# A change to a kernel

A Trainium2 kernel in raw Bass. Each change is traced through the code before it is run; then its result is given, and at the end why.

## The inputs

The reference program's inputs, by name, type and shape:

~~~text
L0_attn_x: float32 [16, 256, 128]
L0_attn_w_qkv: float32 [128, 384]
L0_attn_b_qkv: float32 [384]
L0_attn_w_out: float32 [128, 128]
L0_attn_b_out: float32 [128]
L0_attn_w1_rpe: float32 [1, 32]
L0_attn_b1_rpe: float32 [32]
L0_attn_w2_rpe: float32 [32, 16]
L0_attn_b2_rpe: float32 [16]
L0_ffn_router_weight: float32 [8, 128]
L0_ffn_router_bias: float32 [8]
L0_ffn_gate_up_proj: float32 [8, 128, 512]
L0_ffn_gate_up_bias: float32 [8, 512]
L0_ffn_down_proj: float32 [8, 256, 128]
L0_ffn_down_bias: float32 [8, 128]
L1_attn_qk_w: float32 [128, 256]
L1_attn_qk_b: float32 [256]
L1_attn_v_w: float32 [128, 128]
L1_attn_cproj_w: float32 [128, 128]
L1_attn_resid_gain: float32 [1, 16, 1, 1]
L1_attn_skip_gain: float32 [1, 16, 1, 1]
L1_attn_centre_gain: float32 [1, 16, 1, 1]
L1_ffn_W: float32 [128, 128]
L1_ffn_b: float32 [128]
L1_ffn_V_r: float32 [128, 32]
L1_ffn_C: float32 [128, 32]
~~~

## The kernel

This version passes the check below. Parts that the changes do not touch are left out, as marked.

~~~python
from contextlib import ExitStack
import concourse.bass as bass
from concourse import mybir
ALU = mybir.AluOpType
ACT = mybir.ActivationFunctionType
F32 = mybir.dt.float32
BF16 = mybir.dt.bfloat16
U32 = mybir.dt.uint32
I32 = mybir.dt.int32
AX = mybir.AxisListType
P = 128
B, T, D = 16, 256, 128
H, HD = 16, 8
Q4 = 4
NT = B * T // P
E, I = 8, 256
# ... lines 17 to 22 stand in the diff
EPS = 1e-5
QSCALE = float(HD) ** -0.5
NEG = -1.0e30
PARTS = 3
# ... lines 27 to 30 left out
C_EYE, C_MA, C_MB = 0, P, 2 * P
C_UT = 3 * P
C_RANK = C_UT + T + P
# ... lines 34 to 40 stand in the diff
    def __init__(self, k, J=0, period=3, count=B):
        self.k, self.J, self.period, self.count = k, J, period, count
    def n(self, d=0):
        return self.k + d + self.period * self.J
    def turn(self, d=0):
        return (self.k + d) // self.period + self.J
    def has(self, d=0):
        return 0 <= self.k + d < self.count
    def buf(self, d=0):
        return (self.k + d) % self.period
class Shared:
    pass
def build(nc, x_in, w_qkv, b_qkv, w_out, b_out, w1_rpe, b1_rpe, w2_rpe, b2_rpe, router_w, router_b,
          gu_w, gu_b, down_w, down_b, qk_w, qk_b, v_w, cproj_w, resid, skip, centre, f_w, f_b, f_v, f_c,
          consts, rel, out):
    with ExitStack() as ctx:
        def sb(name, shape, dt=F32):
            return ctx.enter_context(nc.sbuf_tensor(name, shape, dt))
        def sem(name):
            return ctx.enter_context(nc.semaphore(name))
        v = Shared()
        v.sem = sem
        v.x_in, v.w_qkv, v.b_qkv, v.w_out, v.b_out, v.w1_rpe = x_in, w_qkv, b_qkv, w_out, b_out, w1_rpe
        v.b1_rpe, v.w2_rpe, v.b2_rpe, v.router_w, v.router_b, v.gu_w = b1_rpe, w2_rpe, b2_rpe, router_w, router_b, gu_w
        v.gu_b, v.down_w, v.down_b, v.qk_w, v.qk_b, v.v_w = gu_b, down_w, down_b, qk_w, qk_b, v_w
        v.cproj_w, v.resid, v.skip, v.centre, v.f_w, v.f_b = cproj_w, resid, skip, centre, f_w, f_b
# ... lines 67 to 73 stand in the diff
        v.ks = sb("ks", [P, 3, H, T], BF16)
        v.tabB = sb("tabB", [P, H, TAB])
        v.tabA = sb("tabA", [P, H, TAB], BF16)
        v.vpad = sb("vpad", [P, 3, 8, 160])
        v.onespad = sb("onespad", [P, 4, 32])
        v.cst = sb("cst", [P, C_ALL])
# ... lines 80 to 92 left out
        v.rb = sb("rb", [1, 4 * E])
        v.ones = sb("ones", [1, P])
        v.feff = sb("feff", [P, D])
# ... lines 96 to 101 stand in the diff
        v.qkr = sb("qkr", [P, 2, T])
        v.qk3 = sb("qk3", [P, 2, PARTS, T], BF16)
        v.mx = sb("mx", [P, 3, 2, H])
        v.mres = sb("mres", [P, 2, H])
        v.m3 = sb("m3", [P, PARTS, 2, H], BF16)
        v.mT = sb("mT", [PARTS * 2 * H, P], BF16)
        v.rden = sb("rden", [P, T])
        v.on = sb("on", [P, T])
        v.yt = sb("yt", [P, T])
# ... lines 111 to 119 stand in the diff
        v.bias_f = nc.dram_tensor("bias_f", (H, REL), F32, kind="Internal")
# ... lines 121 to 128 stand in the diff
        experts(nc, v)
        middle(nc, v)
        attention(nc, v, 1)
def setup(nc, v):
    sem = v.sem
    ps, cst, x, gate, xnT, stat = v.ps, v.cst, v.x, v.gate, v.xnT, v.stat
    at = [0]
    def take(n, rows=P):
        at[0] += n
        assert at[0] <= v.scratch.shape[1]
        return v.scratch[0:rows, at[0] - n:at[0]]
# ... lines 140 to 142 left out
    wqkv, wqk = take(3 * P), take(2 * P)
    rows = take(6 * P, 1).rearrange("p (a b) -> p a b", b=P)
    rowsp = take(6 * P, 1).rearrange("p (a b) -> p a b", b=P)
    gains = take(3 * H).rearrange("p (a h) -> p a h", h=H)
# ... lines 147 to 153 stand in the diff
    rt = v.scratch[:, 0:7 * NT * E].rearrange("p (k t e) -> p k t e", k=7, e=E)
    small = v.scratch[:, 7 * NT * E:7 * NT * E + 4 * NT + 3 * E]
    eye = cst[:, C_EYE:C_EYE + P]
    flip = cst[:, C_FLIP:C_FLIP + P]
    tabs = (v.tabA[:].rearrange("p h u -> p (h u)"), v.tabB[:].rearrange("p h u -> p (h u)"))
    NB = H * TAB // 512
    c_load = sem("su_consts")
    x_load = sem("su_x")
    r_load = sem("su_rpe")
    w_load = sem("su_weights")
# ... lines 164 to 173 left out
    cleared = sem("su_cleared")
# ... lines 175 to 181 left out
    with nc.Block() as block:
        def routing(dve):
            L, cand, one1, L2, one2, both, ew = (rt[:, k] for k in range(7))
            m1, m2, rk, gap = (small[:, NT * k:NT * k + NT] for k in range(4))
            cnt, tiles, ends = (small[:, 4 * NT + E * k:4 * NT + E * k + E] for k in range(3))
            rank = cst[:, C_RANK:C_RANK + E].unsqueeze(1).broadcast_to([P, NT, E])
            steps = [0]
            def step(ins):
                ins.then_inc(ro, 1)
                steps[0] += 1
                dve.wait_ge(ro, steps[0])
# ... lines 193 to 205 left out
            nc.vector.tensor_tensor(both, one1, one2, ALU.add).then_inc(chosen, 1)
# ... lines 207 to 220 left out
            step(nc.vector.tensor_tensor(run, run, ps[:, 0, 0:NT * E].rearrange("p (t e) -> p t e", e=E), ALU.add))
            step(nc.vector.scalar_tensor_tensor(run, tiles.unsqueeze(1).broadcast_to([P, NT, E]), float(P), run,
                                                ALU.mult, ALU.add))
            for k, hot in enumerate((one1, one2)):
# ... lines 225 to 234 stand in the diff
            step(nc.vector.tensor_reduce(m2, ew, AX.X, ALU.add))
            step(nc.vector.reciprocal(v.wt[:, 0, :], m2))
            step(nc.vector.tensor_tensor(v.wt[:, 1, :], v.wt[:, 0, :], gap, ALU.mult))
        @block.sync
        def _(sp):
            for half in range(2):
                sp.dma_start(x[:, 16 * half:16 * half + 16, :],
                             v.x_in[8 * half:8 * half + 8].rearrange("b (c p) d -> p (b c) d", p=P)).then_inc(x_load, 16)
            sp.dma_start(cst[:, :], v.consts[:, :]).then_inc(c_load, 16)
# ... lines 244 to 270 left out
            for dst, src in loads:
                sp.dma_start(dst, src).then_inc(w_load, 16)
# ... lines 273 to 279 left out
            for i, src in enumerate((v.bias_r, v.bias_f)):
                sp.dma_start((v.tabA, v.tabB)[i][:], bass.AP(src, 1, [[1, P], [REL, H], [1, TAB]])).then_inc(tab_ld[i], 16)
            sp.wait_ge(eb_parts, 5)
            sp.dma_start(v.bias3_d[:].rearrange("c r n -> r c n"), b3[:]).then_inc(eb_load, 16)
# ... lines 284 to 290 stand in the diff
            nc.gpsimd.memset(v.zrow[:], 0.0).then_inc(zeroed, 1)
            for buf in range(3):
                nc.gpsimd.memset(v.qs[:, buf].bitcast(F32), 0.0).then_inc(zeroed, 1)
                nc.gpsimd.memset(v.ks[:, buf].bitcast(F32), 0.0).then_inc(zeroed, 1)
            nc.gpsimd.memset(v.vpad[:], 0.0).then_inc(zeroed, 1)
            nc.gpsimd.memset(v.onespad[:], 0.0).then_inc(zeroed, 1)
            pool.wait_ge(zeroed, 9)
            for i in range(4):
                nc.gpsimd.memset(v.onespad[:, i, 8 * i:8 * i + 8], 1.0).then_inc(zeroed, 1)
            pool.wait_ge(zeroed, 13)
            nc.gpsimd.memset(v.ks[32:64].rearrange("p b h t -> p (b h t)").bitcast(F32), PAIR_OF_ONES).then_inc(zeroed, 1)
        @block.vector
        def _(dve):
            nc.vector.memset(v.eps[:], EPS).then_inc(ln, 1)
            nc.vector.memset(zero, 0.0).then_inc(zero_tile, 1)
# ... lines 306 to 308 left out
            nc.vector.tensor_scalar(hid[0:RPE, :], relb, rpc[:, 0:1], rpc[:, 1:2], ALU.mult, ALU.add).then_inc(hidden, 1)
# ... lines 310 to 314 left out
            nc.vector.tensor_copy(v.eyeb[:], eye).then_inc(copied, 1)
            nc.vector.tensor_copy(v.maskA[:], cst[:, C_MA:C_MA + P]).then_inc(copied, 1)
            nc.vector.tensor_copy(v.maskB[:], cst[:, C_MB:C_MB + P]).then_inc(copied, 1)
# ... lines 318 to 322 left out
            dve.wait_ge(w_load, 16 * W_LOADS)
# ... lines 324 to 328 left out
            for a in (0, 1, 3, 4):
                nc.vector.tensor_copy(rowsp[:, a, :].rearrange("p (d i q) -> p d i q", d=HD, i=4),
                                      rows[:, a, :].rearrange("p (q i d) -> p d i q", q=4, i=4)).then_inc(copied, 1)
# ... lines 332 to 364 left out
        def _(act):
            layernorm_scalar(nc, act, v, ln, sq, rs)
            for g in range(G):
                act.wait_ge(tr, g + 1)
                nc.scalar.activation(xnT[:, 512 * g:512 * g + 512], ps[:, 4 + g % 2, :], ACT.Copy).then_inc(trc, 1)
            for k in range(2 * NB):
                act.wait_ge(tab_mm, k + 1)
                n = k % NB
                nc.scalar.activation(tabs[k // NB][:, 512 * n:512 * n + 512], ps[:, 4 + k % 3, :], ACT.Copy).then_inc(tab_cp, 1)
                if k == 2 * NB - 8:
                    act.wait_ge(gaps, 2)
                    ew, gap = rt[:, 6], small[:, 3 * NT:4 * NT]
                    nc.scalar.activation(ew, ew, ACT.Exp).then_inc(ex, 1)
                    nc.scalar.activation(gap, gap, ACT.Exp).then_inc(ex, 1)
        @block.tensor
        def _(pe):
# ... lines 381 to 413 left out
            for k in range(2 * NB):
# ... lines 415 to 421 left out
                if k == NB:
# ... lines 423 to 425 left out
                    nc.tensor.matmul(ps[:, 1, 0:NT * E], ones128, both, start=True, stop=True).then_inc(counted, 1)
def layernorm_ready(g):
    return 7 if g < G // 2 else 13
def layernorm_vector(nc, dve, v, ln, sq, rs, x_load=None):
    for half in range(2):
# ... lines 431 to 434 left out
        if x_load is not None:
            dve.wait_ge(x_load, 16 * (half + 1))
        nc.vector.tensor_reduce(s, xh, AX.X, ALU.add).then_inc(ln, 1)
        dve.wait_ge(ln, n + 1)
        nc.vector.tensor_scalar(m, s, 1.0 / D, None, ALU.mult).then_inc(ln, 1)
        dve.wait_ge(ln, n + 2)
        nc.vector.tensor_tensor(gh, xh, m.unsqueeze(2).broadcast_to([P, 16, D]), ALU.subtract).then_inc(ln, 1)
        dve.wait_ge(sq, half + 1)
        nc.vector.tensor_reduce(var, v.squares, AX.X, ALU.add).then_inc(ln, 1)
# ... lines 444 to 446 left out
        nc.vector.tensor_tensor(gh, gh, r.unsqueeze(2).broadcast_to([P, 16, D]), ALU.mult).then_inc(ln, 1)
def layernorm_scalar(nc, act, v, ln, sq, rs):
    for half in range(2):
        a = slice(16 * half, 16 * half + 16)
        act.wait_ge(ln, 6 * half + 4)
        nc.scalar.activation(v.squares, v.gate[:, a, :], ACT.Square).then_inc(sq, 1)
        act.wait_ge(ln, 6 * half + 5)
        nc.scalar.activation(v.stat[:, 2, a], v.stat[:, 1, a], ACT.Sqrt, bias=v.eps[:, 0:1], scale=1.0 / D).then_inc(rs, 1)
def pipeline(eng, body, first, loop, rounds, last, period, count):
    for k in range(first, loop):
        body(Step(k, 0, period, count))
    with eng.Fori(0, rounds) as J:
        for r in range(period):
            body(Step(loop + r, J, period, count))
    for k in range(loop + period * rounds, last + 1):
# ... lines 462 to 484 stand in the diff
    sig = sem("ex_sig")
    glu = sem("ex_glu")
    a_done = sem("ex_a_done")
# ... lines 488 to 507 stand in the diff
        def _(pe):
            def expert(s, d):
                return nc.tensor.value_load(v.owner[0:1, bass.ds(s.n(d), 1)], min_val=0, max_val=E - 1)
            def body(s):
                if s.has(1):
                    b = s.buf(1)
# ... lines 514 to 520 stand in the diff
                    if s.has(-4):
                        pe.wait_ge(a_evac, s.n(-4) + 1)
                    for c in range(2):
                        mm = nc.tensor.transpose(ps[:, 4 + b, P * c:P * c + P], ac[:, b, P * c:P * c + P], eye)
                    mm.then_inc(a_full, 1)
                if s.has():
# ... lines 527 to 534 stand in the diff
                    nc.tensor.matmul(ps[:, b, :], xgT[:, b, :], wgu[:, bass.ds(e, 1), :].rearrange("p a n -> p (a n)"),
                                     start=True, stop=False)
                    nc.tensor.matmul(ps[:, b, :], onesb, gub[:, bass.ds(e, 1), :].rearrange("p a n -> p (a n)"),
                                     start=False, stop=True).then_inc(gu_full, 1)
                if s.has(-3):
                    b = s.buf(-3) % 2
# ... lines 541 to 547 stand in the diff
                                         wdn[:, bass.ds(e, 1), c, :].rearrange("p a n -> p (a n)"), start=(c == 0), stop=False)
                    nc.tensor.matmul(o, onesb, dnb[:, bass.ds(e, 1), :].rearrange("p a n -> p (a n)"),
# ... lines 550 to 552 left out
        def _(act):
            def body(s):
                if s.has(1):
                    b = s.buf(1) % 2
                    act.wait_ge(x_full, s.n(1) + 1)
                    if s.has(-1):
                        act.wait_ge(gu_full, s.n(-1) + 1)
                    nc.scalar.activation(xgT[:, b, :], ps[:, 2 + b, 0:P], ACT.Copy).then_inc(x_evac, 1)
                if s.has(-2):
                    b = s.buf(-2) % 2
                    act.wait_ge(a_full, s.n(-2) + 1)
                    if s.has(-4):
                        act.wait_ge(dn_full, s.n(-4) + 1)
                    nc.scalar.activation(acT[:, b, :], ps[:, 4 + b, 0:I], ACT.Copy).then_inc(a_evac, 1)
                if s.has():
                    b = s.buf() % 2
                    act.wait_ge(clipped, 2 * s.n() + 1)
# ... lines 570 to 585 stand in the diff
                    dve.wait_ge(glu, s.n(-1) + 1)
                    dve.wait_ge(clipped, 2 * (s.n(-1) + 1))
                    if s.has(-3):
                        dve.wait_ge(a_full, s.n(-3) + 1)
                    nc.vector.scalar_tensor_tensor(ac[:, b, :], up[:, b, :], 1.0, gl[:, b, :], ALU.add, ALU.mult
                                                   ).then_inc(a_done, 1)
                if s.has():
                    b = s.buf() % 2
                    dve.wait_ge(gu_full, s.n() + 1)
                    if s.has(-2):
                        dve.wait_ge(glu, s.n(-2) + 1)
                        dve.wait_ge(a_done, s.n(-2) + 1)
                    nc.vector.tensor_scalar(gt[:, b, :], ps[:, b, 0:I], LIMIT, None, ALU.min).then_inc(clipped, 1)
                    nc.vector.tensor_scalar(up[:, b, :], ps[:, b, I:2 * I], LIMIT, -LIMIT, ALU.min, ALU.max
                                            ).then_inc(clipped, 1)
                if s.has(-3):
# ... lines 602 to 628 stand in the diff
    eps_set = sem("mi_eps")
    def tiles(a, g):
        return a[:, 4 * g:4 * g + 4, :]
    def four(a):
        return a.rearrange("p (t d) -> p t d", d=D)
# ... lines 634 to 661 stand in the diff
                nc.vector.tensor_tensor(four(y), four(y), tiles(gate, g), ALU.mult).then_inc(res, 1)
                dve.wait_ge(res, n + 2)
                nc.vector.tensor_tensor(tiles(x, g), tiles(x, g), four(y), ALU.add).then_inc(res, 1)
                dve.wait_ge(res, n + 3)
                nc.vector.tensor_reduce(stat[:, 0, 4 * g:4 * g + 4], tiles(x, g), AX.X, ALU.add).then_inc(res, 1)
                dve.wait_ge(res, n + 4)
                nc.vector.tensor_scalar(stat[:, 3, 4 * g:4 * g + 4], stat[:, 0, 4 * g:4 * g + 4], 1.0 / D, None, ALU.mult
                                        ).then_inc(res, 1)
                dve.wait_ge(res, n + 5)
                nc.vector.tensor_tensor(tiles(gate, g), tiles(x, g),
                                        stat[:, 3, 4 * g:4 * g + 4].unsqueeze(2).broadcast_to([P, 4, D]), ALU.subtract
                                        ).then_inc(res, 1)
            def variance(g):
                dve.wait_ge(sqd, g + 1)
                nc.vector.tensor_reduce(stat[:, 1, 4 * g:4 * g + 4], four(sqr[:, g % 2]), AX.X, ALU.add).then_inc(nrm, 1)
# ... lines 677 to 682 left out
                                        ).then_inc(nrm, 1)
            def silu(g):
                dve.wait_ge(s2, g + 1)
# ... lines 686 to 692 stand in the diff
                if g >= 3:
                    silu(g - 3)
                if g < G:
                    normalise(g)
        @block.scalar
        def _(act):
# ... lines 699 to 706 stand in the diff
                if g < G:
                    act.wait_ge(res, 6 * g + 6)
                    nc.scalar.activation(four(sqr[:, g % 2]), tiles(gate, g), ACT.Square).then_inc(sqd, 1)
                    act.wait_ge(nrm, 3 * g + 1)
                    nc.scalar.activation(stat[:, 2, 4 * g:4 * g + 4], stat[:, 1, 4 * g:4 * g + 4], ACT.Sqrt,
                                         bias=v.eps[:, 0:1], scale=1.0 / D).then_inc(sqt, 1)
                if 1 <= g <= G:
                    act.wait_ge(tr, g)
                    nc.scalar.activation(xnT[:, 512 * g - 512:512 * g], ps[:, (g - 1) % 4, :], ACT.Copy).then_inc(trc, 1)
        @block.tensor
        def _(pe):
            def ffn(g):
                pe.wait_ge(trc, g + 1)
                if g >= 4:
                    pe.wait_ge(gd, g - 3)
                for c in range(4):
                    t = 4 * g + c
                    o = ps[:, 4 + g % 4, D * c:D * c + D]
                    nc.tensor.matmul(o, v.ones[0:1, 0:P], v.fb[:], start=(c == 0), stop=False, skip_group_check=True)
                    mm = nc.tensor.matmul(o, xnT[:, P * t:P * t + P], v.feff[:], start=False, stop=True,
                                          skip_group_check=True)
                mm.then_inc(fm, 1)
            for g in range(G):
                pe.wait_ge(nrm, 3 * g + 3)
                if g >= 4:
                    pe.wait_ge(trc, g - 3)
                for c in range(4):
                    mm = nc.tensor.transpose(ps[:, g % 4, P * c:P * c + P], gate[:, 4 * g + c, :], eye)
                mm.then_inc(tr, 1)
                if g >= 1:
                    ffn(g - 1)
            ffn(G - 1)
class Units:
    def __init__(self, count):
        self.count = count
        self.order = [("A", 0), ("A", 1), ("A", 2)]
# ... lines 743 to 749 left out
    def before(self, k, pos):
        n = len(self.order) * k + pos - 3
        while n >= 0:
            kk, p = divmod(n, len(self.order))
            kind, j = self.order[p]
# ... lines 755 to 758 left out
def attention(nc, v, layer):
    U = Units(8 if layer == 0 else 6)
    NU = U.count
    ps, x, gate, xnT, probs, qs, ks = v.ps, v.x, v.gate, v.xnT, v.probs, v.qs, v.ks
    cst, vpad, onespad, cols, xb, vcen = v.cst, v.vpad, v.onespad, v.cols, v.xb, v.vcen
    qkf, qkr, qk3, mx, mres, m3, mT = v.qkf, v.qkr, v.qk3, v.mx, v.mres, v.m3, v.mT
    rden, on, yt, eyeb, maskA, maskB = v.rden, v.on, v.yt, v.eyeb, v.maskA, v.maskB
    wqk, wo = (v.wqk0, v.wo0) if layer == 0 else (v.wqk1, v.wo1)
    bq, bk = (0, 1) if layer == 0 else (3, 4)
    ring = ps[:, 0:6, :].rearrange("p (s b) n -> p s (b n)", s=3)
    od = ps[:, 6, :]
    misc = ps[:, 7, :]
    def sem(name):
        return v.sem(f"l{layer}_{name}")
    full = {"A": sem("a_full"), "B": sem("b_full")}
# ... lines 774 to 798 stand in the diff
        for back in range(0, -3, -1):
            for m in reversed(MISC[:at] if back == 0 else MISC):
                if s.has(back + LAG[m]):
                    eng.wait_ge(EVAC[m], COUNT[m] * (s.n(back + LAG[m]) + 1))
# ... lines 803 to 811 left out
    with nc.Block() as block:
        @block.sync
        def _(sp):
            def ahead(*counts):
                return [c if isinstance(c, int) else sp.snap(sp.to_reg(c)) for c in counts]
            def stacks(s):
                b = s.buf(1)
                made, stored, scored = ahead(s.n(1) + 1, 16 * (s.turn(1) + 1), NU * (s.n(-2) + 1))
                sp.wait_ge(s3_done, made)
                sp.dma_start(v.parts_d[b].rearrange("a c p t -> p a c t"), qk3[:]).then_inc(part_st[b], 16)
                sp.wait_ge(part_st[b], stored)
                if s.has(-2):
                    sp.wait_ge(full["B"], scored)
                part = v.parts_d[b].rearrange("a c (d h) t -> a (c d) h t", d=HD)
                for row, n in ((0, 3), (3, 2), (5, 1)):
                    sp.dma_start(qs[8 * row:8 * (row + n), b], part[0, 0:8 * n]).then_inc(stack_ld[b], 16)
                for row, c in enumerate((0, 0, 0, 1, 1, 2)):
                    sp.dma_start(ks[8 * row:8 * row + 8, b], part[1, 8 * c:8 * c + 8]).then_inc(stack_ld[b], 16)
                sp.dma_start(qs[QROWS:QROWS + PARTS, b], v.zrow[:].unsqueeze(1).broadcast_to([PARTS, H, T])
                             ).then_inc(stack_ld[b], 16)
            def maxima(s):
                b = s.buf()
                turned, stored, scored = ahead(s.n() + 1, 16 * (s.turn() + 1), NU * (s.n() + 1))
                sp.wait_ge(mt_evac, turned)
                sp.dma_start(v.max_d[b].rearrange("c t h p -> (c t h) p"), mT[:]).then_inc(max_st[b], 16)
                sp.wait_ge(max_st[b], stored)
                sp.wait_ge(full["A"], scored)
                for t in range(2):
                    sp.dma_start(qs[QROWS:QROWS + PARTS, b, :, P * t:P * t + P], v.max_d[b, :, t]
                                 ).then_inc(max_ld[b], 16)
            def body(s):
                if s.has(1):
                    stacks(s)
# ... lines 845 to 850 stand in the diff
                if layer:
                    sp.wait_ge(out_st[b], 16 * uses)
        def rest_one(eng, ops, s):
            eng.wait_ge(s1_done, s.n(1) + 1)
            ops.tensor_tensor(qkr[:], qkf[:], qk3[:, :, 0, :], ALU.subtract).then_inc(r1_done, 1)
        def rest_two(eng, ops, s):
            eng.wait_ge(s2_done, s.n(1) + 1)
            ops.tensor_tensor(qk3[:, :, 2, :], qkr[:], qk3[:, :, 1, :], ALU.subtract).then_inc(s3_done, 1)
# ... lines 859 to 869 stand in the diff
                    if s.has(1):
                        rest_one(pool, nc.gpsimd, s)
                        rest_two(pool, nc.gpsimd, s)
                emit(pool, body)
        @block.vector
        def _(dve):
            def maximum(s, j, slot):
                heads, t, w = heads_of("A", j)
                dve.wait_ge(full["A"], NU * s.n() + j + 1)
                nc.vector.tensor_reduce(mx[:, s.buf(), t, heads[0]:heads[-1] + 1],
                                        ring[:, slot].rearrange("p (h n) -> p h n", n=w), AX.X, ALU.max
                                        ).then_inc(used["A"], 1)
            def add_bias(s, j, slot):
                heads, c, _ = heads_of("B", j)
                off = P * (1 - c)
                dve.wait_ge(full["B"], NU * s.n(-1) + j + 1)
                if s.has(-2):
                    dve.wait_ge(pv_done, NU * s.n(-2) + j + 1)
                nc.vector.tensor_tensor(probs[:, j, :].rearrange("p (h n) -> p h n", n=T),
                                        ring[:, slot].rearrange("p (h n) -> p h n", n=T),
                                        v.tabB[:, heads[0]:heads[0] + 4, off:off + T], ALU.add).then_inc(used["B"], 1)
            def divide(s):
                b = s.buf(-2)
                dve.wait_ge(pv_done, NU * (s.n(-2) + 1))
# ... lines 894 to 897 left out
                if layer == 0:
                    nc.vector.tensor_tensor(on[:], od[:, 0:T], rden[:], ALU.mult).then_inc(on_done, 1)
# ... lines 900 to 902 left out
            def add_shape(s):
                b = s.buf(-2)
                dve.wait_ge(e_full, s.n(-2) + 1)
                dve.wait_ge(on_done, s.n(-2) + 1)
                nc.vector.tensor_tensor(on[:], misc[:, 0:T], on[:], ALU.add).then_inc(e_evac, 1)
            def maximum_parts(s):
                m = mx[:, s.buf()]
                n = 4 * s.n()
                dve.wait_ge(used["A"], NU * (s.n() + 1))
                if s.has(-1):
                    dve.wait_ge(mt_full, s.n(-1) + 1)
                nc.vector.tensor_scalar(m3[:, 0], m, -1.0, None, ALU.mult).then_inc(max_parts, 1)
                dve.wait_ge(max_parts, n + 1)
                nc.vector.scalar_tensor_tensor(mres[:], m, -1.0, m3[:, 0], ALU.mult, ALU.subtract).then_inc(max_parts, 1)
# ... lines 917 to 920 left out
            def project(s):
# ... lines 922 to 925 left out
                if layer == 0:
                    if s.k == 2:
                        dve.wait_ge(sorted_in, 16 * TOPK * NT)
                    nc.vector.tensor_tensor(g, o, v.bo[:].unsqueeze(1).broadcast_to([P, 2, D]), ALU.add).then_inc(y_evac, 1)
                else:
                    xt = x[:, bass.ds(s.n(-2) * 2, 2), :]
                    if s.has(-3):
                        dve.wait_ge(out_st[s.buf(-3)], 16 * (s.turn(-3) + 1))
                    nc.vector.tensor_tensor(y, o, g, ALU.mult).then_inc(y_evac, 1)
                    dve.wait_ge(y_evac, s.n(-2) + 1)
                    nc.vector.tensor_tensor(y, xt, y, ALU.add).then_inc(fin_done, 1)
            def body(s):
                if s.has(-2):
                    divide(s)
                for pos, (kind, j) in enumerate(U.order):
# ... lines 941 to 946 left out
                    if layer == 0 and s.has(1):
                        if pos == 1:
                            rest_one(dve, nc.vector, s)
                        if pos == 4:
# ... lines 951 to 956 stand in the diff
            def parts_one(s):
                b = s.buf(1)
                act.wait_ge(qk_full, s.n(1) + 1)
                if s.has():
                    act.wait_ge(s3_done, s.n() + 1)
                nc.scalar.activation(qkf[:, 0], misc[:, 0:T], ACT.Identity, bias=cols[:, bq:bq + 1], scale=QSCALE
                                     ).then_inc(qk_evac, 1)
                nc.scalar.activation(qkf[:, 1], misc[:, T:2 * T], ACT.Identity, bias=cols[:, bk:bk + 1]
                                     ).then_inc(qk_evac, 1)
                act.wait_ge(qk_evac, 2 * (s.n(1) + 1))
                if s.has():
                    act.wait_ge(part_st[s.buf()], 16 * (s.turn() + 1))
# ... lines 969 to 972 left out
            def values(s):
                b = s.buf()
                act.wait_ge(v_full, s.n() + 1)
                if s.has(-3):
                    act.wait_ge(pv_done, NU * (s.n(-3) + 1))
# ... lines 978 to 980 left out
                for c in range(2):
                    nc.scalar.activation(dst[:, 4 * c:4 * c + 4, :, 0:HD],
                                               pv[:, c, 0, :].rearrange("p (q i d) -> p q i d", q=4, i=4), ACT.Copy
                                         ).then_inc(v_evac, 1)
                if layer:
                    if s.has(-3):
                        act.wait_ge(e_full, s.n(-3) + 1)
                    nc.scalar.activation(vcen[:, b], pv[:, :, 1, :], ACT.Copy).then_inc(v_evac, 1)
            def max_rows(s):
                b = s.buf()
                act.wait_ge(mt_full, s.n() + 1)
                if s.has(-1):
                    act.wait_ge(max_st[s.buf(-1)], 16 * (s.turn(-1) + 1))
                nc.scalar.activation(mT[:], misc[0:PARTS * 2 * H, 0:P // 2].bitcast(BF16), ACT.Copy).then_inc(mt_evac, 1)
# ... lines 995 to 1008 left out
            def body(s):
# ... lines 1010 to 1028 left out
        def _(pe):
            def batch_tokens(s, d):
                return xnT[:, bass.ds(s.n(d) * T, T)]
            def slot_free(s, pos):
                former = U.before(s.k, pos)
                if former:
                    kind, j, back = former
# ... lines 1036 to 1100 left out
            def body(s):
# ... lines 1102 to 1104 left out
                for pos, (kind, j) in enumerate(U.order):
# ... lines 1106 to 1120 left out
                    if layer and pos == 5 and s.has(-2):
# ... lines 1122 to 1127 left out
                        nc.tensor.matmul(misc[:, P:T], vc[:, 1], cst[:, C_UT + T:C_UT + T + P], start=False, stop=True,
                                         skip_group_check=True).then_inc(e_full, 1)
# ... lines 1130 to 1151 left out
def _constants():
# ... lines 1153 to 1159 left out
    c[:, C_MB:C_MB + P] = np.where(n >= p, 0.0, NEG)
    share = np.float32(1.0) / (t + 1).astype(np.float32)
    c[:, C_UT:C_UT + T] = np.where(p <= t, share, 0.0)
# ... lines 1163 to 1169 stand in the diff
    f = (np.sign(r) * np.log1p(np.abs(r))).astype(np.float32)
    return c, np.concatenate([f, -f])[None, :].astype(np.float32)
# ... lines 1172 to 1189 left out
~~~

## The check

Each version is built for the chip and then run in the instruction-level simulator with its race detector on. The run must end, and the outputs must be finite and agree with the reference within bounds. A version can fail by a data race, a semaphore race, a deadlock, NaN or inf, wrong values, a read of memory that it has not written, or a refusal by the build. The simulator fills memory that was never written with NaN and refuses most reads of bytes that still belong to an earlier tile.

## Change 1, to the kernel above

~~~diff
--- before.py
+++ after.py
@@ -17,6 +17,8 @@
 TOPK = 2
 G = 8
 SLOT_TILES = NT * TOPK + E
+FLIGHT = 8
+SPARE = FLIGHT * P
 RPE = 32
 RANK = 32
 ALPHA, LIMIT = 1.702, 7.0
@@ -34,7 +36,9 @@
 C_FLIP = C_RANK + E
 C_BEFORE = C_FLIP + 128
 C_TILES = C_BEFORE + 128
-C_ALL = C_TILES + NT + SLOT_TILES
+C_ROWS = C_TILES + NT + SLOT_TILES
+C_SPARE = C_ROWS + NT
+C_ALL = C_SPARE + FLIGHT
 W_LOADS, R_LOADS = 20, 5
 PAIR_OF_ONES = float.fromhex("0x1.007f00p+0")
 class Step:
@@ -67,7 +71,8 @@
         v.f_v, v.f_c, v.consts, v.rel, v.out = f_v, f_c, consts, rel, out
         v.ps = ctx.enter_context(nc.psum_tensor("ps", [P, 8, 512], F32))
         v.x = sb("x", [P, NT, D])
-        v.gate = sb("gate", [P, NT, D])
+        v.rows = sb("rows", [P, NT, D + 2])
+        v.gate = v.rows[:, :, 0:D]
         v.xnT = sb("xnT", [P, NT * P])
         v.probs = sb("probs", [P, 8, 1024])
         v.qs = sb("qs", [P, 3, H, T], BF16)
@@ -96,6 +101,7 @@
         v.fb = sb("fb", [1, D])
         v.wt = sb("wt", [P, TOPK, NT])
         v.place = sb("place", [P, TOPK, NT], U32)
+        v.rowid = sb("rowid", [P, TOPK, NT])
         v.owner = sb("owner", [1, SLOT_TILES], I32)
         v.xb = sb("xb", [P, T])
         v.qkf = sb("qkf", [P, 2, T])
@@ -111,9 +117,10 @@
         v.stat = sb("stat", [P, 4, NT])
         v.zrow = sb("zrow", [PARTS, T], BF16)
         v.eps = sb("eps", [P, 1])
-        tabs = v.tabB[:, :, :].rearrange("p h u -> p (h u)")
-        v.wgu = tabs[:, 0:E * 2 * I].rearrange("p (e n) -> p e n", e=E)
-        v.wdn = tabs[:, E * 2 * I:E * 3 * I].rearrange("p (e c n) -> p e c n", e=E, c=2)
+        v.wgu = v.qs[:, 1:3].rearrange("p b h t -> p (b h t)").bitcast(F32).rearrange("p (e n) -> p e n", e=E)
+        v.wdn = v.ks[:, 1].rearrange("p h t -> p (h t)").bitcast(F32).rearrange("p (e c n) -> p e c n", e=E, c=2)
+        v.biases = v.tabA[:].rearrange("p h u -> p (h u)")[:, 0:5 * E * P]
+        v.w_load, v.b_zero, v.b_load = sem("ex_weights"), sem("ex_bias_zero"), sem("ex_biases")
         v.squares = v.probs[:, 6:8, :].rearrange("p a b -> p (a b)").rearrange("p (t d) -> p t d", d=D)
         v.vcen = v.tabA[:, 0:6, 0:256].bitcast(F32).rearrange("p (b c) n -> p b c n", c=2)
         v.scratch = v.probs[:, 0:6, :].rearrange("p a b -> p (a b)")
@@ -121,8 +128,8 @@
         v.bias_r = nc.dram_tensor("bias_r", (H, REL), BF16, kind="Internal")
         v.parts_d = nc.dram_tensor("parts_d", (3, 2, PARTS, P, T), BF16, kind="Internal")
         v.bias3_d = nc.dram_tensor("bias3_d", (PARTS, 5 * E, P), BF16, kind="Internal")
-        v.slots_in = nc.dram_tensor("slots_in", (SLOT_TILES * P, D), F32, kind="Internal")
-        v.slots_out = nc.dram_tensor("slots_out", (SLOT_TILES * P, D), F32, kind="Internal")
+        v.slots_in = nc.dram_tensor("slots_in", (SLOT_TILES * P, D + 2), F32, kind="Internal")
+        v.mixed = nc.dram_tensor("mixed", (SPARE + TOPK * B * T, D), F32, kind="Internal")
         v.max_d = nc.dram_tensor("max_d", (3, PARTS, 2, H, P), BF16, kind="Internal")
         setup(nc, v)
         attention(nc, v, 0)
@@ -147,7 +154,7 @@
     bor, bvb, fw = take(P, 1), take(P), take(P)
     fv, fc, fvT, fcT, rw = take(RANK), take(RANK), take(P, RANK), take(P, RANK), take(P, E)
     flipb = take(P // 2).bitcast(BF16)
-    zero = take(D)
+    zero = take(D + 2)
     b40 = v.qkf[0:5 * E, 0, 0:P]
     b3 = v.qk3[0:5 * E, 0, :, 0:P]
     ones128 = fw
@@ -225,10 +232,11 @@
                 step(nc.vector.tensor_tensor(cand, hot, run, ALU.mult))
                 step(nc.vector.tensor_reduce(m1, cand, AX.X, ALU.add))
                 step(nc.vector.tensor_copy(v.place[:, k, :], m1))
+                step(nc.vector.tensor_scalar(v.rowid[:, k, :], cst[:, C_ROWS:C_SPARE], float(k * B * T), None, ALU.add))
             own = one1.rearrange("p t e -> p (t e)")[0:1, 0:SLOT_TILES]
-            step(nc.vector.tensor_scalar(own, cst[0:1, C_TILES + NT:C_ALL], ends[0:1, 0:1], None, ALU.is_ge))
+            step(nc.vector.tensor_scalar(own, cst[0:1, C_TILES + NT:C_ROWS], ends[0:1, 0:1], None, ALU.is_ge))
             for e in range(1, E - 1):
-                step(nc.vector.scalar_tensor_tensor(own, cst[0:1, C_TILES + NT:C_ALL], ends[0:1, e:e + 1], own,
+                step(nc.vector.scalar_tensor_tensor(own, cst[0:1, C_TILES + NT:C_ROWS], ends[0:1, e:e + 1], own,
                                                     ALU.is_ge, ALU.add))
             step(nc.vector.tensor_copy(v.owner[:], own))
             dve.wait_ge(ex, 2)
@@ -284,7 +292,7 @@
             sp.wait_ge(eb_load, 48)
             sp.wait_ge(zero_tile, 1)
             sp.dma_start(v.slots_in[:, :].rearrange("(t p) d -> p t d", p=P),
-                         zero.unsqueeze(1).broadcast_to([P, SLOT_TILES, D])).then_inc(cleared, 16)
+                         zero.unsqueeze(1).broadcast_to([P, SLOT_TILES, D + 2])).then_inc(cleared, 16)
             sp.wait_ge(cleared, 16)
         @block.gpsimd
         def _(pool):
@@ -462,23 +470,23 @@
         body(Step(k, 0, period, count))
 def experts(nc, v):
     sem = v.sem
-    ps, cst, wgu, wdn = v.ps, v.cst, v.wgu, v.wdn
+    ps, cst, wgu, wdn, biases = v.ps, v.cst, v.wgu, v.wdn, v.biases
     eye = cst[:, C_EYE:C_EYE + P]
     at = [0]
     def take(n):
         at[0] += n
         return v.probs[:].rearrange("p a b -> p (a b)")[:, at[0] - n:at[0]]
-    xg = take(4 * P).rearrange("p (b n) -> p b n", b=4)
+    xg = take(FLIGHT * (D + 2)).rearrange("p (b n) -> p b n", b=FLIGHT)
+    rows = take(FLIGHT).bitcast(U32)
     xgT = take(2 * P).rearrange("p (b n) -> p b n", b=2)
     gt, up, sg, gl, ac, acT = (take(2 * I).rearrange("p (b n) -> p b n", b=2) for _ in range(6))
     yo = take(4 * D).rearrange("p (b n) -> p b n", b=4)
     onesb = take(P // 2).bitcast(BF16)
-    biases = v.tabA[:].rearrange("p h u -> p (h u)")[:, 0:5 * E * P]
     gub = biases[:, 0:4 * E * P].rearrange("p (e n) -> p e n", e=E)
     dnb = biases[:, 4 * E * P:5 * E * P].rearrange("p (e n) -> p e n", e=E)
-    w_load, b_zero, b_load = sem("ex_weights"), sem("ex_bias_zero"), sem("ex_biases")
-    x_load = [sem(f"ex_x{i}") for i in range(4)]
-    y_store = [sem(f"ex_y{i}") for i in range(4)]
+    ones_set = sem("ex_ones")
+    x_load = [sem(f"ex_x{i}") for i in range(FLIGHT)]
+    y_store = [sem(f"ex_y{i}") for i in range(FLIGHT)]
     x_full, x_evac = sem("ex_x_full"), sem("ex_x_evac")
     gu_full = sem("ex_gu_full")
     clipped = sem("ex_clipped")
@@ -488,20 +496,16 @@
     a_full, a_evac = sem("ex_a_full"), sem("ex_a_evac")
     dn_full, y_evac = sem("ex_dn_full"), sem("ex_y_evac")
     def run(eng, body):
-        pipeline(eng, body, -1, 7, 16, SLOT_TILES + 2, 4, SLOT_TILES)
+        pipeline(eng, body, -1, 7, 8, SLOT_TILES + 3, FLIGHT, SLOT_TILES)
     with nc.Block() as block:
         @block.sync
         def _(sp):
-            sp.dma_start(wgu, v.gu_w.rearrange("e h n -> h e n")).then_inc(w_load, 16)
-            sp.dma_start(wdn, v.down_w.rearrange("e (c i) h -> i e c h", c=2)).then_inc(w_load, 16)
-            sp.wait_ge(b_zero, 2)
-            sp.dma_start(biases[0:PARTS, :], v.bias3_d[:].rearrange("c r n -> c (r n)")).then_inc(b_load, 16)
             def body(s):
                 if s.has(1):
                     b = s.buf(1)
-                    if s.has(-3):
-                        read = s.n(-3) + 1
-                        sp.wait_ge(x_full, read if isinstance(read, int) else sp.snap(sp.to_reg(read)))
+                    if s.has(-7):
+                        turn = 16 * (s.turn(-7) + 1)
+                        sp.wait_ge(y_store[b], turn if isinstance(turn, int) else sp.snap(sp.to_reg(turn)))
                     sp.dma_start(xg[:, b, :], v.slots_in[bass.ds(s.n(1) * P, P), :]).then_inc(x_load[b], 16)
             run(sp, body)
         @block.tensor
@@ -514,7 +518,7 @@
                     pe.wait_ge(x_load[b], 16 * (s.turn(1) + 1))
                     if s.has(-1):
                         pe.wait_ge(x_evac, s.n(-1) + 1)
-                    nc.tensor.transpose(ps[:, 2 + b % 2, 0:P], xg[:, b, :], eye).then_inc(x_full, 1)
+                    nc.tensor.transpose(ps[:, 2 + b % 2, 0:P], xg[:, b, 0:D], eye).then_inc(x_full, 1)
                 if s.has(-2):
                     b = s.buf(-2) % 2
                     pe.wait_ge(a_done, s.n(-2) + 1)
@@ -527,8 +531,7 @@
                     b = s.buf() % 2
                     e = expert(s, 0)
                     if s.k == 0:
-                        pe.wait_ge(w_load, 32)
-                        pe.wait_ge(b_load, 16)
+                        pe.wait_ge(ones_set, 1)
                     pe.wait_ge(x_evac, s.n() + 1)
                     if s.has(-2):
                         pe.wait_ge(clipped, 2 * (s.n(-2) + 1))
@@ -541,7 +544,7 @@
                     e = expert(s, -3)
                     pe.wait_ge(a_evac, s.n(-3) + 1)
                     if s.has(-5):
-                        pe.wait_ge(y_evac, s.n(-5) + 1)
+                        pe.wait_ge(y_evac, 2 * (s.n(-5) + 1))
                     o = ps[:, 6 + b, 0:D]
                     for c in range(2):
                         nc.tensor.matmul(o, acT[:, b, P * c:P * c + P],
@@ -570,16 +573,10 @@
                     if s.has(-2):
                         act.wait_ge(glu, s.n(-2) + 1)
                     nc.scalar.activation(sg[:, b, :], gt[:, b, :], ACT.Sigmoid, scale=ALPHA).then_inc(sig, 1)
-                if s.has(-3):
-                    act.wait_ge(y_evac, s.n(-3) + 1)
-                    act.dma_start(v.slots_out[bass.ds(s.n(-3) * P, P), :], yo[:, s.buf(-3), :]).then_inc(y_store[s.buf(-3)], 16)
             run(act, body)
-            for b in range(4):
-                act.wait_ge(y_store[b], 16 * (SLOT_TILES // 4))
         @block.vector
         def _(dve):
-            nc.vector.memset(biases.bitcast(F32), 0.0).then_inc(b_zero, 1)
-            nc.vector.memset(onesb, 1.0).then_inc(b_zero, 1)
+            nc.vector.memset(onesb, 1.0).then_inc(ones_set, 1)
             def body(s):
                 if s.has(-1):
                     b = s.buf(-1) % 2
@@ -602,27 +599,40 @@
                     dve.wait_ge(dn_full, s.n(-3) + 1)
                     if s.has(-7):
                         dve.wait_ge(y_store[s.buf(-7)], 16 * (s.turn(-7) + 1))
-                    nc.vector.tensor_copy(yo[:, s.buf(-3), :], ps[:, 6 + s.buf(-3) % 2, 0:D]).then_inc(y_evac, 1)
+                    b = s.buf(-3)
+                    nc.vector.tensor_tensor(rows[:, b:b + 1], xg[:, b, D:D + 1], cst[:, C_SPARE + b:C_SPARE + b + 1], ALU.max
+                                            ).then_inc(y_evac, 1)
+                    nc.vector.tensor_scalar(yo[:, b % 4, :], ps[:, 6 + b % 2, 0:D], xg[:, b, D + 1:D + 2], None, ALU.mult
+                                            ).then_inc(y_evac, 1)
             run(dve, body)
         @block.gpsimd
         def _(pool):
             def body(s):
+                if s.has(-4):
+                    pool.wait_ge(y_evac, 2 * (s.n(-4) + 1))
                 if s.has():
                     b = s.buf() % 2
                     pool.wait_ge(sig, s.n() + 1)
                     if s.has(-2):
                         pool.wait_ge(a_done, s.n(-2) + 1)
                     nc.gpsimd.tensor_tensor(gl[:, b, :], gt[:, b, :], sg[:, b, :], ALU.mult).then_inc(glu, 1)
+                if s.has(-4):
+                    b = s.buf(-4)
+                    nc.gpsimd.indirect_dma_start(v.mixed[:, :], bass.IndirectOffsetOnAxis(ap=rows[:, b:b + 1], axis=0),
+                                                 yo[:, b % 4, :], None).then_inc(y_store[b], 16)
             run(pool, body)
+            for b in range(FLIGHT):
+                pool.wait_ge(y_store[b], 16 * (SLOT_TILES // FLIGHT))
 def middle(nc, v):
     sem = v.sem
     ps, gate, x, xnT, cst, stat = v.ps, v.gate, v.x, v.xnT, v.cst, v.stat
     eye = cst[:, C_EYE:C_EYE + P]
     flat = v.probs[:].rearrange("p a b -> p (a b)")
-    ys = flat[:, 0:2048].rearrange("p (g k n) -> p g k n", g=2, k=TOPK)
-    sgm = flat[:, 2048:3072].rearrange("p (g n) -> p g n", g=2)
-    sqr = flat[:, 3072:4096].rearrange("p (g n) -> p g n", g=2)
-    got = [sem("mi_gathered0"), sem("mi_gathered1")]
+    ys = flat[:, 0:4096].rearrange("p (g k n) -> p g k n", g=4, k=TOPK)
+    sgm = flat[:, 4096:5120].rearrange("p (g n) -> p g n", g=2)
+    sqr = flat[:, 5120:6144].rearrange("p (g n) -> p g n", g=2)
+    got = [sem(f"mi_loaded{i}") for i in range(4)]
+    cleared = sem("mi_stacks_cleared")
     mix, s1 = sem("mi_mix"), sem("mi_sigmoid")
     res, sqd, sqt, nrm = sem("mi_residual"), sem("mi_squares"), sem("mi_sqrt"), sem("mi_normalise")
     tr, trc, fm, s2, gd = sem("mi_tr"), sem("mi_trc"), sem("mi_ffn"), sem("mi_ffn_sigmoid"), sem("mi_gate")
@@ -634,28 +644,27 @@
     with nc.Block() as block:
         @block.gpsimd
         def _(pool):
+            nc.gpsimd.memset(v.qs[:, 1:3].bitcast(F32), 0.0).then_inc(cleared, 1)
+            nc.gpsimd.memset(v.ks[:, 1].bitcast(F32), 0.0).then_inc(cleared, 1)
+            pool.wait_ge(cleared, 2)
+            nc.gpsimd.memset(v.ks[32:64, 1].bitcast(F32), PAIR_OF_ONES).then_inc(cleared, 1)
+        @block.sync
+        def _(sp):
             for g in range(G):
-                if g >= 2:
-                    pool.wait_ge(res, 6 * (g - 1))
+                if g >= 4:
+                    sp.wait_ge(res, 6 * (g - 3))
                 for k in range(TOPK):
-                    for c in range(4):
-                        nc.gpsimd.indirect_dma_start(ys[:, g % 2, k, D * c:D * c + D], None, v.slots_out[:, :],
-                                                     bass.IndirectOffsetOnAxis(ap=v.place[:, k, 4 * g + c:4 * g + c + 1], axis=0)
-                                                     ).then_inc(got[g % 2], 16)
+                    sp.dma_start(four(ys[:, g % 4, k]),
+                                 v.mixed[SPARE + B * T * k + 512 * g:SPARE + B * T * k + 512 * g + 512, :].rearrange("(c p) d -> p c d", p=P)
+                                 ).then_inc(got[g % 4], 16)
         @block.vector
         def _(dve):
             nc.vector.memset(v.eps[:], EPS).then_inc(eps_set, 1)
-            def weigh(g):
-                dve.wait_ge(got[g % 2], 16 * 8 * (g // 2 + 1))
-                n = 3 * g
-                for k in range(TOPK):
-                    y = four(ys[:, g % 2, k])
-                    nc.vector.tensor_tensor(y, y, v.wt[:, k, 4 * g:4 * g + 4].unsqueeze(2).broadcast_to([P, 4, D]), ALU.mult
-                                            ).then_inc(mix, 1)
-                dve.wait_ge(mix, n + 2)
-                nc.vector.tensor_tensor(ys[:, g % 2, 0], ys[:, g % 2, 0], ys[:, g % 2, 1], ALU.add).then_inc(mix, 1)
+            def mixture(g):
+                dve.wait_ge(got[g % 4], 32 * (g // 4 + 1))
+                nc.vector.tensor_tensor(ys[:, g % 4, 0], ys[:, g % 4, 0], ys[:, g % 4, 1], ALU.add).then_inc(mix, 1)
             def residual(g):
-                y, n = ys[:, g % 2, 0], 6 * g
+                y, n = ys[:, g % 4, 0], 6 * g
                 dve.wait_ge(s1, g + 1)
                 nc.vector.tensor_tensor(y, y, sgm[:, g % 2], ALU.mult).then_inc(res, 1)
                 dve.wait_ge(res, n + 1)
@@ -686,7 +695,7 @@
                 nc.vector.tensor_tensor(tiles(gate, g), four(ps[:, 4 + g % 4, :]), tiles(gate, g), ALU.mult).then_inc(gd, 1)
             for g in range(G + 3):
                 if g < G:
-                    weigh(g)
+                    mixture(g)
                 if g < G:
                     residual(g)
                     variance(g)
@@ -699,8 +708,8 @@
             act.wait_ge(eps_set, 1)
             for g in range(G + 3):
                 if g < G:
-                    act.wait_ge(mix, 3 * g + 3)
-                    nc.scalar.activation(sgm[:, g % 2], ys[:, g % 2, 0], ACT.Sigmoid).then_inc(s1, 1)
+                    act.wait_ge(mix, g + 1)
+                    nc.scalar.activation(sgm[:, g % 2], ys[:, g % 4, 0], ACT.Sigmoid).then_inc(s1, 1)
                 if g >= 3:
                     act.wait_ge(fm, g - 2)
                     nc.scalar.activation(tiles(gate, g - 3), four(ps[:, 4 + (g - 3) % 4, :]), ACT.Sigmoid).then_inc(s2, 1)
@@ -774,25 +783,31 @@
     used = {"A": sem("a_used"), "B": sem("b_used")}
     exp_done = sem("exp_done") if layer == 0 else used["B"]
     pv_done = sem("pv_done")
-    qk_full, v_full, e_full = sem("qk_full"), sem("v_full"), sem("e_full")
+    qk_full, v_full = sem("qk_full"), sem("v_full")
     y_full, mt_full = sem("y_full"), sem("mt_full")
-    qk_evac, v_evac, e_evac = sem("qk_evac"), sem("v_evac"), sem("e_evac")
+    qk_evac, v_evac = sem("qk_evac"), sem("v_evac")
     y_evac, mt_evac = sem("y_evac"), sem("mt_evac")
     s1_done, r1_done, s2_done, s3_done = sem("s1"), sem("r1"), sem("s2"), sem("s3")
     xb_done = sem("xb")
     max_parts = sem("max_parts")
     rd_done, on_done = sem("rd"), sem("on")
-    y_done, fin_done = sem("y"), sem("fin")
     part_st = [sem(f"part_st{i}") for i in range(3)]
     stack_ld = [sem(f"stack_ld{i}") for i in range(3)]
     max_st = [sem(f"max_st{i}") for i in range(3)]
     max_ld = [sem(f"max_ld{i}") for i in range(3)]
-    out_st = [sem(f"out_st{i}") for i in range(3)]
-    sorted_in = sem("sorted_in")
+    if layer == 0:
+        sorted_in = sem("sorted_in")
+        labelled = sem("labelled")
+    else:
+        e_full, e_evac = sem("e_full"), sem("e_evac")
+        fin_done = sem("fin")
+        out_st = [sem(f"out_st{i}") for i in range(3)]
     STACK_DMAS = 10
     MISC = ["QK", "V", "E", "Y", "M"] if layer else ["QK", "V", "Y", "M"]
     LAG = {"QK": 1, "V": 0, "E": -2, "Y": -2, "M": 0}
-    EVAC = {"QK": qk_evac, "V": v_evac, "E": e_evac, "Y": y_evac, "M": mt_evac}
+    EVAC = {"QK": qk_evac, "V": v_evac, "Y": y_evac, "M": mt_evac}
+    if layer:
+        EVAC["E"] = e_evac
     COUNT = {"QK": 2, "V": 3 if layer else 2, "E": 1, "Y": 1, "M": 1}
     def misc_free(eng, s, use):
         at = MISC.index(use)
@@ -845,6 +860,14 @@
                 if s.has():
                     maxima(s)
             emit(sp, body)
+            if layer == 0:
+                sp.wait_ge(full["B"], NU * (B - 1))
+                sp.dma_start(v.wgu, v.gu_w.rearrange("e h n -> h e n")).then_inc(v.w_load, 16)
+                sp.dma_start(v.wdn, v.down_w.rearrange("e (c i) h -> i e c h", c=2)).then_inc(v.w_load, 16)
+                sp.wait_ge(v.b_zero, 1)
+                sp.dma_start(v.biases[0:PARTS, :], v.bias3_d[:].rearrange("c r n -> c (r n)")).then_inc(v.b_load, 16)
+                sp.wait_ge(v.w_load, 32)
+                sp.wait_ge(v.b_load, 16)
             for b in range(3):
                 uses = len(range(b, B, 3))
                 sp.wait_ge(max_ld[b], 32 * uses)
@@ -859,11 +882,16 @@
         @block.gpsimd
         def _(pool):
             if layer == 0:
-                for t in range(NT):
-                    for k in range(TOPK):
+                for k in range(TOPK):
+                    if k:
+                        pool.wait_ge(sorted_in, 16 * NT)
+                    nc.gpsimd.tensor_copy(v.rows[:, :, D:D + 1], v.rowid[:, k].unsqueeze(2)).then_inc(labelled, 1)
+                    nc.gpsimd.tensor_copy(v.rows[:, :, D + 1:D + 2], v.wt[:, k].unsqueeze(2)).then_inc(labelled, 1)
+                    pool.wait_ge(labelled, 2 * (k + 1))
+                    for t in range(NT):
                         nc.gpsimd.indirect_dma_start(v.slots_in[:, :],
                                                      bass.IndirectOffsetOnAxis(ap=v.place[:, k, t:t + 1], axis=0),
-                                                     gate[:, t, :], None).then_inc(sorted_in, 16)
+                                                     v.rows[:, t, :], None).then_inc(sorted_in, 16)
                 pool.wait_ge(sorted_in, 16 * TOPK * NT)
             else:
                 def body(s):
@@ -951,6 +979,9 @@
                             rest_two(dve, nc.vector, s)
                     if pos == 7 and s.has(-2):
                         project(s)
+                if layer == 0 and s.k == B:
+                    dve.wait_ge(full["A"], NU * B)
+                    nc.vector.memset(v.biases.bitcast(F32), 0.0).then_inc(v.b_zero, 1)
             emit(dve, body)
         @block.scalar
         def _(act):
@@ -1163,7 +1194,9 @@
     c[:, C_UT + T:C_UT + T + P] = np.where(P + p <= t, share, 0.0)[:, P:T]
     c[:, C_BEFORE:C_BEFORE + P] = p < n
     c[:, C_TILES:C_TILES + NT] = P * np.arange(NT)[None, :]
-    c[:, C_TILES + NT:C_ALL] = np.arange(SLOT_TILES)[None, :]
+    c[:, C_TILES + NT:C_ROWS] = np.arange(SLOT_TILES)[None, :]
+    c[:, C_ROWS:C_SPARE] = SPARE + P * np.arange(NT)[None, :] + p
+    c[:, C_SPARE:C_ALL] = P * np.arange(FLIGHT)[None, :] + p
     c[:, C_FLIP:C_FLIP + P] = p == P - 1 - n
     c[:, C_RANK:C_RANK + E] = E - np.arange(E)[None, :]
     r = np.arange(-T, T).astype(np.float32)
~~~

### Trace

1. Inventory, in diff order.
- Constants: FLIGHT=8, SPARE=1024; C_ROWS (32 columns) and C_SPARE (8) join `cst`.
- `v.rows` [P,32,130], with `gate` as a view of it; `rowid` added.
- `wgu` moves to qs bufs 1-2, `wdn` to ks buf 1, `biases` stays on tabA; their three semaphores are hoisted.
- `slots_in` becomes 130 wide; `mixed` has 1024+8192 rows; `zero` is 130 wide.
- Routing writes `rowid`.
- Experts: period 8, 8-deep `xg`, `rows`, y_evac doubled, scatter on gpsimd, Act store removed.
- Middle: plain loads with four `got` semaphores; Pool restores the stacks.
- Attention: some semaphores per layer, weight loads in layer 0's tail, labelled scatter, bias memset at `s.k == B`.
- `_constants` fills the new columns.

2. Sizes. qs[:,1:3] holds 2·16·256 = 8192 bf16 = 4096 fp32 = 8·512. ks[:,1] gives 2048 fp32 = 8·2·128. tabA needs TAB ≥ 320 for 5120 bf16. The old `wdn` fitted 6144 fp32 in tabB, so TAB ≥ 384. All fit. The probs takes in experts are 1040+8+256+3072+512+64 = 4952 of 8192. Middle uses 6144. SBUF growth is 256 (rows) + 256 (rowid) + 160 (cst) = 672 bytes per partition. Lines 80 to 92 are left out, so no total can be formed. Semaphores: nine are dropped from attention; one labelled, one ones_set, eight load/store, two got and one cleared are added, net four. The printed ones stay below the 256 on the core, of which some are reserved.

3. Setup. `zero = take(D + 2)` is the last take shown and starts past the visible 3000 columns, clear of the 1944 of rt/small. Its memset covers the full view, and the clear DMA covers 72·128 rows of 130 before `sp.wait_ge(cleared, 16)`. `rowid[:, k]` is 1024+128t+p+4096k, at most 9215, inside 9216 rows. `step` counts itself, so an extra step shifts no printed wait.

4. Does labelling race with the scatter? For k=0, two copies give labelled 2 and `pool.wait_ge(labelled, 2 * (k + 1))` holds the DMAs. For k=1, `pool.wait_ge(sorted_in, 16 * NT)` needs 512, and only 32 DMAs of 16 have been issued, so every read of the old labels is finished. DVE first overwrites gate in project at k=2 after `sorted_in` 1024; Pool depends on no DVE work there. The gate view has pitch 130, and the printed uses index it in three dimensions. That closes both.

5. Does the early load of `wgu` overwrite live stacks? `sp.wait_ge(full["B"], NU * (B - 1))` is 8·15 = 120, so batches 0 to 14 have finished B. Batch 13 used buf 1, batch 14 buf 2, and batch 15 sits in 15%3 = 0. Stack reuse needs the same count: `NU * (s.n(-2) + 1)` with n(-2)=14 is 120. A for batch 14 was waited in `maxima`, before its maxima were loaded. SP issues all stack writes before the tail. No live buffer is hit.

6. Does the bias memset hit a live table? DVE waits `full["A"]` 128 at k=16, so every A score is done. The printed B path reads tabB only, which is no longer overwritten. PE's bodies are left out, so a B read of tabA cannot be excluded by print, yet none appears. k=16 lies in the static tail, since batch lags run to k=17 and body steps for `has()` stop at 15. SP waits b_zero 1, then w_load 32 and b_load 16 before the block ends. PE in experts therefore needs only ones_set.

7. Pipeline trips: -1..6, then 8 rounds of 8 cover 7..70, then 71..75. Tile 71 is scattered at k=75. Each y_store gets 9·16 = 144, matching `16 * (SLOT_TILES // FLIGHT)`. Largest looped load: k=14, J=7, n(1)=71.

8. Is xg reused safely? At k=7 SP loads tile 8 in buf 0 and waits y_store[0] ≥ 16, which is tile 0's scatter. That scatter follows both DVE reads of columns D and D+1, and the transpose precedes them through gu, a and dn. Middle, k=20: tile 21 in buf 5 waits for tile 13, turn 1, value 32. Last, tile 71 in buf 7 waits for tile 63, turn 7, value 128. DVE reads xg's tail after dn_full, which follows PE's x_load wait.

9. yo and rows. DVE at k writes yo[(k-3)%4], last used by tile k-7, whose y_store it waits. rows[b] was used by tile k-11; SP's load of tile k-3 waited on that store. Closed through the chain. PE waits `2 * (s.n(-5) + 1)`, so the in-order second DVE instruction has left bank 6+b.

10. Deadlock from Pool's wait at the top? Pool step k needs y_evac of tile k-4, made in DVE step k-1. That step needs glu k-2 and k-3, gu_full k-1, dn_full k-4 and y_store k-8, issued in Pool step k-4. PE step k-1 needs a_done k-3 and x_load k, itself behind y_store k-8. Act step k-1 needs glu k-3. Nothing needs glu k, so no cycle forms.

11. Operands. `ALU.max` of fp32 [P,1] columns writes U32 integers below 9216, exact under fp32 arithmetic. The weight is a fp32 pointer scalar, with one PSUM tensor input. Pool touches no PSUM. The Trainium skill's DMA page wants unique destination indices within one scatter: spare rows are 128b+p, real ones ≥1024 and assigned once. Tile t+8 reusing the spares is loaded only after t's store. Empty slots hold 0, giving a spare row and weight 0 on a finite product.

12. Middle. Group g reads rows 1024+4096k+512g.. in (c p) order, matching rowid. got[g%4] reaches 32 per use; g=4 waits res ≥ 6, i.e. residual(0) complete, and g=7 waits 24. mix is now g+1; Act's sigmoid follows it, and residual follows s1. sgm reuse at g: mixture(g) comes after residual(g-2) in DVE order with res waits.

13. Are stacks restored? Layer 1 needs zeros and the ones rows. Pool zeroes qs[:,1:3] and ks[:,1], waits cleared 2, then writes rows 32:64. The GPSIMD page says consecutive Pool instructions do not order the cores; this wait supplies it. The final memset is handed over by the block's end, as is the last DVE silu.

14. Removed names: e_full, e_evac, fin and out_st occur in print in layer-1 paths, sorted_in in layer 0. `EVAC["E"]` is read only when MISC contains "E". y_done has no printed user.

15. Weighing. No fault follows from the printed lines. The riskiest access is the weight DMA into qs/ks inside layer 0, closed by `full["B"]` ≥ 120. What remains is hidden: total SBUF, tabA readers, and PE's larger unrolled body with 16 value loads. The forecast is a pass.

Verdict before the run: it passes the check (chance of passing: 82 in 100).

### Result

The version passed the check.

## Why change 1 passed

A near version failed with a data race:

~~~text
RaceCondition: Single-core race (core 0)
WRITE(mixed) without proper synchronization with prior op WRITE(mixed) that updates ex_y4 to 144, but this WRITE only waited on ex_y4 >= 128. Both are SDMA packets (numbered per (queue, engine) ring, over the whole run, in the order their producers registered them): prior is packets on SWDGE queue 0 (qPoolDynamic) engines 0,1,2,3,4,5,6,7,8,9,10,11,12,13,14,15 (#132 on engine 0); current is packets on SWDGE queue 0 (qPoolDynamic) engines 0,1,2,3,4,5,6,7,8,9,10,11,12,13,14,15 (#133 on engine 0): the two DMAs spray these bytes over their engines differently (or the simulator does not know which e [cut]
[cut]
~~~

From that version to this one (the hunks that bear on the fault; 8 others are left out):

~~~diff
--- before.py
+++ after.py
@@ -18,4 +18,6 @@
 G = 8
 SLOT_TILES = NT * TOPK + E
+FLIGHT = 8
+SPARE = FLIGHT * P
 RPE = 32
 RANK = 32
@@ -36,5 +38,6 @@
 C_TILES = C_BEFORE + 128
 C_ROWS = C_TILES + NT + SLOT_TILES
-C_ALL = C_ROWS + NT
+C_SPARE = C_ROWS + NT
+C_ALL = C_SPARE + FLIGHT
 W_LOADS, R_LOADS = 20, 5
 PAIR_OF_ONES = float.fromhex("0x1.007f00p+0")
@@ -127,5 +130,5 @@
         v.bias3_d = nc.dram_tensor("bias3_d", (PARTS, 5 * E, P), BF16, kind="Internal")
         v.slots_in = nc.dram_tensor("slots_in", (SLOT_TILES * P, D + 2), F32, kind="Internal")
-        v.mixed = nc.dram_tensor("mixed", (1 + TOPK * B * T, D), F32, kind="Internal")
+        v.mixed = nc.dram_tensor("mixed", (SPARE + TOPK * B * T, D), F32, kind="Internal")
         v.max_d = nc.dram_tensor("max_d", (3, PARTS, 2, H, P), BF16, kind="Internal")
         setup(nc, v)
@@ -474,6 +477,6 @@
         at[0] += n
         return v.probs[:].rearrange("p a b -> p (a b)")[:, at[0] - n:at[0]]
-    xg = take(8 * (D + 2)).rearrange("p (b n) -> p b n", b=8)
-    rows = xg.bitcast(U32)
+    xg = take(FLIGHT * (D + 2)).rearrange("p (b n) -> p b n", b=FLIGHT)
+    rows = take(FLIGHT).bitcast(U32)
     xgT = take(2 * P).rearrange("p (b n) -> p b n", b=2)
     gt, up, sg, gl, ac, acT = (take(2 * I).rearrange("p (b n) -> p b n", b=2) for _ in range(6))
@@ -598,4 +601,6 @@
                         dve.wait_ge(y_store[s.buf(-7)], 16 * (s.turn(-7) + 1))
                     b = s.buf(-3)
+                    nc.vector.tensor_tensor(rows[:, b:b + 1], xg[:, b, D:D + 1], cst[:, C_SPARE + b:C_SPARE + b + 1], ALU.max
+                                            ).then_inc(y_evac, 1)
                     nc.vector.tensor_scalar(yo[:, b % 4, :], ps[:, 6 + b % 2, 0:D], xg[:, b, D + 1:D + 2], None, ALU.mult
                                             ).then_inc(y_evac, 1)
@@ -614,9 +619,9 @@
                 if s.has(-4):
                     b = s.buf(-4)
-                    nc.gpsimd.indirect_dma_start(v.mixed[:, :], bass.IndirectOffsetOnAxis(ap=rows[:, b, D:D + 1], axis=0),
+                    nc.gpsimd.indirect_dma_start(v.mixed[:, :], bass.IndirectOffsetOnAxis(ap=rows[:, b:b + 1], axis=0),
                                                  yo[:, b % 4, :], None).then_inc(y_store[b], 16)
             run(pool, body)
-            for b in range(8):
-                pool.wait_ge(y_store[b], 16 * (SLOT_TILES // 8))
+            for b in range(FLIGHT):
+                pool.wait_ge(y_store[b], 16 * (SLOT_TILES // FLIGHT))
 def middle(nc, v):
     sem = v.sem
@@ -1191,5 +1196,6 @@
     c[:, C_TILES:C_TILES + NT] = P * np.arange(NT)[None, :]
     c[:, C_TILES + NT:C_ROWS] = np.arange(SLOT_TILES)[None, :]
-    c[:, C_ROWS:C_ALL] = 1 + P * np.arange(NT)[None, :] + p
+    c[:, C_ROWS:C_SPARE] = SPARE + P * np.arange(NT)[None, :] + p
+    c[:, C_SPARE:C_ALL] = P * np.arange(FLIGHT)[None, :] + p
     c[:, C_FLIP:C_FLIP + P] = p == P - 1 - n
     c[:, C_RANK:C_RANK + E] = E - np.arange(E)[None, :]
~~~

The easiest place to break was the scatter of empty slots into `mixed`. `slots_in` is cleared to zero, so an empty slot carries index 0. In the near version that index went straight to the scatter, so empty slots of every tile wrote row 0.

The message fits. `ex_y4` reaches 144 = 16·9 with tile 68. The later write had waited only for 128, which is tile 60. Packets #132 and #133 are neighbours, so the later write is likely tile 69; the message does not name it. Pool never waits for the preceding tile's store, and the Trainium skill's DMA page says one queue orders no writes.

Here `ALU.max` with `cst[:, C_SPARE + b:C_SPARE + b + 1]` turns 0 into 128b+p. Real rows start at `SPARE` = 1024, so they keep their value. Spare rows are then distinct within a scatter and across eight consecutive tiles. Tile t+8 reuses them only after SP's `sp.wait_ge(y_store[b], turn)` for tile t, passed on through x_load, PE, DVE and `y_evac`.

The deciding rule, that overlapping DMA writes need a completion wait, comes from the message and that page. In the near version real rows began at 1 (`1 + P * np.arange(NT)[None, :] + p`), so row 0 held no real result, and the values written there, weight 0 times a finite product, were zeros. Neither version was run on a chip.

The trace in hindsight. Step 11 decided it: empty slots give a spare row, rows are "128b+p", and "Tile t+8 reusing the spares is loaded only after t's store". Step 8 supplies the wait: 16 at k=7, 32 at k=20, 128 at k=70.

Recounted and confirmed: 4952 columns, 672 bytes, a net four semaphores, 9215 as highest row, 120 for `full["B"]`.

Step 15 ranked the weight DMA riskiest; the near version broke at the scatter instead.

Steps 2, 4 and 6 lean on left-out lines: total SBUF, `project`'s operands, and PE's readers of tabA. The pass settles these for the build and the simulator.

To carry over. When a scatter gains padding entries, check which rows they hit in every scatter that can be in flight at once, not only within one, and find the completion wait that precedes each reuse of a spare row.
